# A change to a kernel

A Trainium2 kernel in raw Bass. Each change is traced through the code before it is run; then its result is given, and at the end why.

## The inputs

From the reference program:

~~~python
kernel_name = 'mk_gnn_preln_d2_gnn_r8_32d1f5'
~~~

The reference program's inputs, by name, type and shape:

~~~text
x: float32 [12500, 128]
src: int32 [200000]
dst: int32 [200000]
edge_type_4: int32 [200000]
edge_weight: float32 [200000]
L0_gnn_W1: float32 [4, 128, 128]
L0_gnn_root1: float32 [128, 128]
L0_gnn_b1: float32 [128]
L0_gnn_W2: float32 [4, 128, 128]
L0_gnn_root2: float32 [128, 128]
L0_gnn_b2: float32 [128]
L1_gnn_W: float32 [128, 128]
L1_gnn_b: float32 [128]
~~~

## The kernel

This version passes the check below. Parts that the changes do not touch are left out, as marked.

~~~python
import concourse.bass as bass
from concourse import mybir
from contextlib import ExitStack
P = 128
CG = 4
UG = 4
UC = CG * UG
RING = 4
NSLOT = RING * UC
W = 48
# ... lines 11 to 19 stand in the diff
RANGE_EPS = 1e-8
def build(nc, x, src, dst, etype, weight, W1, root1, b1, W2, root2, b2, W3, b3, out):
    fp32, bf16, i32 = mybir.dt.float32, mybir.dt.bfloat16, mybir.dt.int32
    ALU, ACT, AX = mybir.AluOpType, mybir.ActivationFunctionType, mybir.AxisListType.X
    REDUCE_MAX = bass.bass_isa.ReduceOp.max
    N, D = x.shape
    E = src.shape[0]
    R = W1.shape[0]
    RD = R * D
    NT = -(-N // P)
    last_rows = N - (NT - 1) * P
    ACC = max(NT * P, N + W)
    C = -(-E // P)
    tail_edges = E - (C - 1) * P
    NG = -(-C // CG)
    NU = -(-NG // UG)
    NI = -(-NU // RING)
    NO = NU // SE
    AO = NU // AE
    last_units = NU - (NI - 1) * RING
    last_chunks = C - (NU - 1) * UC
    CT = -(-C // P)
    MB = -(-CT // 4)
# ... lines 43 to 51 stand in the diff
    assert NT % BT == 0 and RING == XR
    assert D == P and RD == 512 and NU == NT and NT % 2 == 0 and last_units == 2 and NI > 4
    assert NG <= 512 and MB >= 4 and CT > 1 and NSLOT <= P and NG == (NU - 1) * UG + 3 and NT % 4 == 2
    table0 = nc.dram_tensor("table0", (N, D), fp32, kind="Internal").ap()
    table1 = nc.dram_tensor("table1", (NT * P, RD), fp32, kind="Internal").ap()
    table2 = nc.dram_tensor("table2", (NT * P, 2 * D), fp32, kind="Internal").ap()
    row_bytes = 4 * D
    in_bytes = [t.rearrange("n d -> (n d)").unsqueeze(0).bitcast(mybir.dt.uint8) for t in (table0, table1, table2)]
    gathered = (table0, table1.rearrange("n (r d) -> (n r) d", d=D), table2.rearrange("n (a d) -> (n a) d", d=D))
    ctx = ExitStack()
    with ctx:
        def sb(name, shape, dt=fp32):
            return ctx.enter_context(nc.sbuf_tensor(name, shape, dt))
# ... lines 65 to 72 stand in the diff
        base_i = sb("base_i", [1, NG], i32)
        first_node = sb("first_node", [P, NU * UG])
        idx = sb("idx", [P, NSLOT], i32)
        rows = sb("rows", [P, NSLOT, D])
        spare = sb("spare", [P, 2, D])
        single_src, single_type = sb("single_src", [NO, P], i32), sb("single_type", [NO, P], i32)
# ... lines 79 to 91 stand in the diff
        tile_T = sb("tile_T", [P, 2, P])
        st = sb("st", [P, 2, RD])
        gagg = st[:, 0, :]
# ... lines 95 to 101 stand in the diff
        zeros = sb("zeros", [P, P])
        row0 = sb("row0", [P, P])
        iota = sb("iota", [P, RD])
# ... lines 105 to 112 left out
        flag = sb("flag", [1, 1], i32)
        gtmp = sb("gtmp", [P, 6])
        bank = [ctx.enter_context(nc.psum_tensor(f"bank{k}", [P, 512], fp32)) for k in range(8)]
        list_ps, first_ps, base_ps, w3_ps, ext_ps, extg_ps = bank[4:8], bank[3], bank[0], bank[5], bank[6], bank[7]
        half_ps, mix_ps, wide_ps, own0_ps, turn_ps = bank[0:4], bank[4], bank[5], bank[6], bank[7]
        own_ps = turn_ps[:, P:2 * P]
        agg_ps, fin_ps, end_ps = bank[0:4], bank[4:6], bank[7]
# ... lines 120 to 126 stand in the diff
        s_cast_a, s_cast_d = sem("s_cast_a"), sem("s_cast_d")
        s_turned = sem("s_turned")
        s_copied_d, s_copied_a = sem("s_copied_d"), sem("s_copied_a")
        s_base, s_base_c = sem("s_base"), sem("s_base_c")
        s_ext, s_ext_t, s_ext_b, s_extg = sem("s_ext"), sem("s_ext_t"), sem("s_ext_b"), sem("s_extg")
        s_flag = sem("s_flag")
        s_w3, s_w3c = sem("s_w3"), sem("s_w3c")
        s_clear = sem("s_clear")
        s_step = sem("s_step")
        s_hold = sem("s_hold")
        s_idx, s_eq, s_window = sem("s_idx"), sem("s_eq"), sem("s_window")
        s_row = [[sem(f"s_row{g}_{k}") for k in range(CG - 1)] for g in range(RING * UG)]
        s_tail = [sem(f"s_tail{k}") for k in range(last_chunks)]
        s_agg, s_acc = sem("s_agg"), sem("s_acc")
        s_begun = sem("s_begun")
        s_single = [[sem(f"s_single{r}{b}") for b in range(2)] for r in range(3)]
        s_single_at = sem("s_single_at")
        s_single_list = sem("s_single_list")
        s_by_act = [sem(f"s_by_act{b}") for b in range(2)]
        s_idx_part, s_agg_part = sem("s_idx_part"), sem("s_agg_part")
        s_stats, s_mv, s_std, s_rstd, s_shift, s_norm, s_tab = (
            sem(n) for n in ("s_stats", "s_mv", "s_std", "s_rstd", "s_shift", "s_norm", "s_tab"))
        s_wide, s_half, s_sums, s_mix = (sem(n) for n in ("s_wide", "s_half", "s_sums", "s_mix"))
        s_hturn, s_hT, s_own0, s_own0_add = (sem(n) for n in ("s_hturn", "s_hT", "s_own0", "s_own0_add"))
        s_prep, s_fin, s_fin_a, s_fin_d = (sem(n) for n in ("s_prep", "s_fin", "s_fin_a", "s_fin_d"))
        s_own, s_own_sb, s_zero = sem("s_own"), sem("s_own_sb"), sem("s_zero")
        s_load = [sem(f"s_load{k}") for k in range(2)]
        s_hload = [sem(f"s_hload{k}") for k in range(2)]
        s_x, s_tabled = [sem(f"s_x{b}") for b in range(NB)], [sem("s_tabled_a"), sem("s_tabled_b")]
        s_stored = [sem("s_stored0"), sem("s_stored1")]
# ... lines 157 to 162 stand in the diff
            eng.wait_ge(s, v)
        def hold(eng, at=None):
            if not isinstance(at, int):
                eng.sem_inc(s_hold)
        def first(b, n):
            return isinstance(b, int) and b < n
# ... lines 169 to 181 left out
        def chunks_of(u):
            return UC if not isinstance(u, int) else min(UC, C - u * UC)
        def group_chunks(u, q):
            return CG if not isinstance(u, int) else min(CG, C - (u * UG + q) * CG)
        def columns(t, n=1):
# ... lines 187 to 229 stand in the diff
        def pairs_of(s):
            return len(range(s, NT // 2, 2))
        def stored_by(r, s, n):
            return 16 * ((0, NT // 2, NT // 2 + pairs_of(s))[r] + n)
# ... lines 234 to 239 left out
        def inner_of(t, s):
            return hT[:, 0, :] if isinstance(t, int) and t == NT - 1 else tile_T[:, s, :]
        def wide_row_of(t, s):
            if isinstance(t, int) and t == NT - 1:
                return sums[:, 0, :, :].rearrange("p g w -> p (g w)")[:, 0:RD]
            return st[:, s, :]
        def agg_of(u, v, q):
# ... lines 247 to 252 stand in the diff
            if b < NB - 1:
                return [(0, BT, P)]
            return [(0, BT - 1, P), (BT - 1, BT, last_rows)]
        ZB = EARLY
        TURNS = (1, 2, 0, 3)
        TABLED = [16 * sum(len(block_parts(b)) for b in bs) for bs in (range(ZB), range(ZB, NB))]
# ... lines 259 to 262 left out
        def _(eng):
            first_edges = src[0:P * P].rearrange("(p e) -> p e", e=P)
            eng.dma_start(first_f.bitcast(i32), first_edges).then_inc(s_first, 16)
# ... lines 266 to 272 left out
            for a, arr in ((1, src), (2, dst), (0, etype), (3, weight)):
                to = lists[a] if arr is weight else lists[a].bitcast(i32)
# ... lines 275 to 288 left out
            def load_pair(to, fr, t, signal):
# ... lines 290 to 293 left out
                else:
                    for k in range(2):
                        n = tile_rows(t + k)
                        eng.dma_start(to[0:n, s + k, :], fr[(t + k) * P:(t + k) * P + n, :]).then_inc(signal[s // 2], 16)
# ... lines 298 to 306 left out
            for to, fr in weights:
                eng.dma_start(to, fr).then_inc(s_weights, 16)
            last = NO * SE * UC * P
            for to, arr in ((single_src, src), (single_type, etype)):
# ... lines 311 to 317 stand in the diff
                for lo, hi, n in block_parts(b):
                    eng.dma_start(table0[(b * BT + lo) * P:(b * BT + hi - 1) * P + n, :].rearrange("(t p) d -> p t d", p=n),
                                  block(b)[0:n, lo:hi, :]).then_inc(s_tabled[b >= ZB], 16)
            for k in range(2):
                eng.wait_ge(s_tabled[k], TABLED[k])
            for t in range(0, XR, 2):
                load_pair(h_rows, table0, t, s_hload)
            def table1_out(t):
                eng.wait_ge(s_fin_a, t + 1)
                eng.dma_start(table1[t * P:(t + 1) * P, :], wide_row_of(t, t % 2)).then_inc(s_stored[t % 2], 16)
# ... lines 328 to 348 left out
            def table_stored(r):
                for s in range(2):
                    eng.wait_ge(s_stored[s], stored_by(r, s, 0))
            def out_pair(t):
                s = t // 2 % 2
                if t < NT - 2:
                    eng.wait_ge(s_fin_d, t + (NT + 2))
                    eng.dma_start(out[t * P:(t + 2) * P, :].rearrange("(a p) d -> p a d", p=P),
                                  st[:, s, 0:2 * D].rearrange("p (a d) -> p a d", a=2)).then_inc(s_stored[s], 16)
                else:
                    for k in range(2):
                        n = tile_rows(t + k)
                        eng.wait_ge(s_fin_d, t + k + (NT + 1))
                        eng.dma_start(out[(t + k) * P:(t + k) * P + n, :], st[0:n, s, k * D:(k + 1) * D]).then_inc(s_stored[s], 16)
                if t + XR < NT:
                    load_x2(t + XR)
            def single_rows(r, j, lo, hi):
                n = single_number(r, j)
                if lo == 0:
# ... lines 368 to 374 stand in the diff
                        else:
                            eng.wait_ge(s_agg, (r0 - 1) * NU + u + 1)
                numbers, table = single_at[r], in_bytes[r]
                to = single_buffer(n).bitcast(mybir.dt.uint8)
                for p in range(lo, hi, OB):
                    found = nc.values_load_multi_w_load_instructions(
                        numbers[j:j + 1, p:p + OB], engines=(mybir.EngineType.SP,), min_val=0,
                        max_val=table.shape[1] - row_bytes,
                        skip_runtime_bounds_check_because="the lists name nodes of the graph alone")[1]
                    for k in range(OB):
                        eng.dma_start(to[p + k:p + k + 1, :], table[0:1, bass.ds(found[k], row_bytes)]
                                      ).then_inc(s_single[r][n % 2], 16)
            def singles(r, u):
                if u < 2:
# ... lines 389 to 397 stand in the diff
                if u > 2:
                    table1_out(u - 3)
                    if u % 2 == 0 and u < NT:
# ... lines 401 to 421 left out
        def _(eng):
# ... lines 423 to 430 left out
            def gather(table, slot, signal):
                eng.indirect_dma_start(
                    out=rows[:, slot, :], out_offset=None, in_=table[:, :],
                    in_offset=bass.IndirectOffsetOnAxis(ap=idx[:, slot:slot + 1], axis=0)).then_inc(signal, 16)
            def gather_unit(table, r, i, v):
# ... lines 436 to 441 left out
                for k in range(chunks_of(u)):
                    if halves and k == HC:
# ... lines 444 to 450 stand in the diff
            eng.wait_ge(s_flag, 1)
            narrow = eng.value_load(flag[0:1, 0:1], min_val=0, max_val=1)
            def table_ready(r):
                if r == 0:
                    for k in range(2):
                        eng.wait_ge(s_tabled[k], TABLED[k])
                else:
                    for s in ((1, 0) if r == 1 else (0, 1)):
                        eng.wait_ge(s_stored[s], stored_by(r, s, 0))
# ... lines 460 to 462 left out
            def general(r):
                table_ready(r)
                with eng.Fori(0, C) as c:
                    eng.wait_ge(s_gidx, c + (r * C + 1))
# ... lines 467 to 479 left out
        def _(eng):
# ... lines 481 to 486 left out
            def table_rows(b, last):
# ... lines 488 to 490 left out
                for lo, hi, n in block_parts(b):
                    for t in range(lo, hi):
                        a = block(b)[0:n, t, :]
                        ins = normalise(a, a, b % 2, t)
# ... lines 495 to 501 left out
            part = lists[0][0:C - full, full:full + P]
# ... lines 503 to 542 left out
            def finish0(t, s, n):
# ... lines 544 to 548 left out
                if t < NT - 1:
                    wait(eng, s_stored[s], n * 16)
                eng.activation(wide_row_of(t, s), wide_of(t)[:, :], ACT.Copy).then_inc(s_fin_a, 1)
            def finish1(t, v, n, events):
# ... lines 553 to 555 left out
                if not isinstance(t, int):
                    eng.wait_ge(s_stored[v // 2], n * 16 + stored_by(1, 0, 0))
                normalise(st[:, v // 2, s * 2 * D:s * 2 * D + D], fin_of(t, s)[:, 0:D], s, 0).then_inc(s_fin_a, 1)
            def finish1_last(events):
                t = NT - 2
                h = t // 2 % 2
                root_of_var(t + events, 0, 2)
# ... lines 563 to 568 stand in the diff
                    eng.activation(sums[:, v % 2, 2 * h:2 * h + w, :].rearrange("p g w -> p (g w)"),
                                   half_ps[v % 2 * 2 + h][:, 0:w * RW], ACT.Copy).then_inc(s_sums, 1)
                def unit(i, v):
                    u = i * RING + v
                    for q in range(UG):
                        n = group_chunks(u, q) if first(u, RING) else 0
# ... lines 575 to 583 left out
                        if n:
                            eng.wait_ge(s_shift, NB + g + 1)
                            for k in range(n):
                                slot = rows[:, v * UC + q * CG + k, :]
                                ins = normalise(slot, slot, p, k)
                            ins.then_inc(s_norm, 1)
                        if q == UG - 1 and u == 0:
# ... lines 591 to 596 stand in the diff
                units(unit)
                sums_out(NU - 1, NU - 1, 0, 2)
                sums_out(NU - 1, NU - 1, 1, NG - (NU - 1) * UG - 2)
                eng.wait_ge(s_acc, NG)
                eng.wait_ge(s_own0_add, NT)
                prep(0, NT - 2, (NT - 2) % 2)
                prep(0, NT - 1, (NT - 1) % 2)
                for t in range(NT - 3, NT):
# ... lines 605 to 645 stand in the diff
                    with eng.Fori(0, C) as c:
                        with eng.Fori(0, NT) as v:
                            event = c * NT + v + 1
                            eng.wait_ge(s_gagg, event)
                            eng.activation(gagg, agg_ps[0][:, :], ACT.Copy).then_inc(s_gagg_sb, 1)
                eng.wait_ge(s_gacc, (r + 1) * C * NT)
# ... lines 652 to 666 left out
            with eng.Else():
                for r in range(3):
                    general(r)
# ... lines 670 to 676 stand in the diff
                return (s_copied_a, t + 1 + (MB if a == 3 else 0)) if a in (0, 3) else (s_copied_d, (a - 1) * MB + t + 1)
            cast = ((s_cast_a, 1), (s_cast_d, 1), (s_cast_d, 2), (s_list[3], 16 * LIST_LOADS))
            for n in range(4 * MB):
                a, t4 = TURNS[n // MB], n % MB
                if n == 3 * MB:
                    eng.wait_ge(s_const_d, N_CONST_D)
                    eng.wait_ge(s_copied_d, 2 * MB)
                    eng.matmul(base_ps[:, 0:NG], row0[:, :], key_col[:, 0:C:CG], start=True, stop=True).then_inc(s_base, 1)
# ... lines 685 to 688 left out
                for t in range(4 * t4, min(4 * t4 + 4, CT)):
                    k = min(P, C - t * P)
                    ins = eng.transpose(list_ps[n % 4][:, (t % 4) * P:(t % 4) * P + k], lists[a][0:k, t * P:(t + 1) * P],
                                        ident[0:k, 0:k])
                ins.then_inc(s_turned, 1)
# ... lines 694 to 705 left out
            def mix(rhs, w):
                for k in range(R):
                    ins = eng.matmul(mix_ps[:, 0:w], W1s[:, k, :], rhs(k), start=(k == 0), stop=(k == R - 1))
# ... lines 709 to 750 left out
            def first_round():
# ... lines 752 to 754 left out
                def unit(i, v):
                    u = i * RING + v
                    for q in range(UG):
                        h = q // 2
                        if q in groups_of(u):
# ... lines 760 to 762 left out
                            for k in range(n):
# ... lines 764 to 773 left out
                                ins = eng.matmul(half_ps[v % 2 * 2 + h][:, q % 2 * RW:(q % 2 + 1) * RW], chunk_rows(0, u, q * CG + k),
                                                 wide[:, v % 2, q * CG + k, :], start=(k == 0), stop=(k == n - 1))
                                if k == 0:
                                    ins.then_inc(s_begun, 1)
                            if q % 2 == 1 or q == groups_of(u)[-1]:
                                ins.then_inc(s_half, 1)
# ... lines 780 to 786 left out
                    if u < NU - 1:
                        own0(u, v % 2)
                        if not first(u, 2):
                            finish0(u - 2, v % 2, (v - 2) % XR)
                units(unit)
                mix_unit(NU - 1, NU - 1, NG - (NU - 1) * UG)
                for t in range(NT - 3, NT):
# ... lines 794 to 799 stand in the diff
                    if u < RING:
                        if r > 1:
                            eng.wait_ge(s_acc, r * NG)
                        eng.wait_ge(s_window, u * 2 + ((r - 1) * 2 * NU + 2))
                    for q in groups_of(u):
# ... lines 805 to 807 left out
                        for k in range(n):
                            slot = v * UC + q * CG + k
                            wait_rows(eng, r, u, q * CG + k)
                            if k == CG - 1 and q == UG - 1 and RING - 1 <= u < NU - 1:
                                eng.wait_ge(s_window, u * 2 + ((r - 1) * 2 * NU + 4))
                            ins = eng.matmul(agg_of(u, v, q)[:, q * W:(q + 1) * W], chunk_rows(r, u, q * CG + k), window[:, slot, :],
                                             start=(k == 0), stop=(k == n - 1))
                            if k == 0:
                                ins.then_inc(s_begun, 1)
                        if q == groups_of(u)[-1]:
                            ins.then_inc(s_agg, 1)
                        if u == NU - 1 and q == LASTQ - 1:
# ... lines 820 to 831 stand in the diff
                    hold(eng)
                    with eng.Fori(0, NT) as v:
                        event = c * NT + v + (r * C * NT + 1)
                        eng.wait_ge(s_gwindow, event)
                        if r == 0:
                            eng.matmul(agg_ps[0][:, :], rows[:, 0, :], gwindow, start=True, stop=True).then_inc(s_gagg, 1)
                            eng.wait_ge(s_gagg_sb, event)
                            mix(lambda k: gagg[:, k * P:(k + 1) * P], P).then_inc(s_gmix, 1)
                        else:
                            eng.matmul(mix_ps[:, 0:P], rows[:, 0, :], gwindow[:, 0:P], start=True, stop=True).then_inc(s_gmix, 1)
# ... lines 842 to 854 left out
            with eng.Else():
                eng.wait_ge(s_clear, 1)
                eng.sem_inc(s_half, 2 * NU)
                eng.sem_inc(s_agg, 2 * NU)
# ... lines 859 to 861 left out
        def _(eng):
            steps = [0]
            def link(ins):
                steps[0] += 1
# ... lines 866 to 872 stand in the diff
            eng.memset(zeros[:, :], 0.0).then_inc(s_const_d, 1)
            eng.memset(row0[0:1, :], 1.0).then_inc(s_const_d, 1)
            eng.wait_ge(s_first_t, 1)
            for u in range(RING):
                eng.tensor_copy(idx[:, u * UC:(u + 1) * UC], first_ps[:, u * UC:(u + 1) * UC]).then_inc(s_idx, 1)
            def mean_and_var(e, p, sources):
                hold(eng, e)
                for k, rows_k in enumerate(sources):
                    ins = eng.bn_stats(stats[0:rows_k.shape[0], p, k, :], rows_k)
                ins.then_inc(s_stats, 1)
                eng.wait_ge(s_stats, e + 1)
                hold(eng, e)
                for k, rows_k in enumerate(sources):
                    n = rows_k.shape[0]
                    ins = eng.bn_aggr(mv[0:n, p, k, :], stats[0:n, p, k, :])
                ins.then_inc(s_mv, 1)
# ... lines 889 to 901 left out
            for a in (1, 2):
                eng.wait_ge(s_list[a], 16 * LIST_LOADS)
                eng.tensor_copy(lists[a][:, 0:full], lists[a][:, 0:full].bitcast(i32))
                part = lists[a][0:C - full, full:full + P]
# ... lines 906 to 963 left out
            eng.tensor_copy(W3T[:, :], w3_ps[:, 0:P])
            eng.tensor_copy(b3row[:, :], w3_ps[:, P:P + D]).then_inc(s_w3c, 1)
# ... lines 966 to 980 stand in the diff
            narrow = eng.value_load(flag[0:1, 0:1], min_val=0, max_val=1)
            def codes():
                link(eng.scalar_tensor_tensor(out=code_col[:, :], in0=src_col[:, :], scalar=float(R), in1=type_col[:, :],
                                              op0=ALU.mult, op1=ALU.add))
            def bases(u, n):
                return nc.values_load_multi_w_load_instructions(
                    base_i[0:1, bass.ds(u * UG, n)], engines=(mybir.EngineType.DVE,), min_val=0, max_val=N - 1,
                    skip_runtime_bounds_check_because="the lists name nodes of the graph alone")[1]
            def add(r, g, base, sums_ps):
                a = acc[:, bass.ds(base, W)]
                if r > 0 or g % UG or g < RING * UG:
                    wait(eng, s_acc, g + r * NG)
                eng.tensor_tensor(a, a, sums_ps, ALU.add).then_inc(s_acc, 1)
# ... lines 994 to 1040 left out
            def take_idx(c, v, n, r=0):
                to, of = idx[:, v * UC:v * UC + n], src_col[:, c:c + n]
# ... lines 1043 to 1047 left out
            def half_idx(u, h, signal):
                eng.wait_ge(s_half, u * 2 + h + 1)
                lo, c = u * UC + h * HC, (u + RING) * UC + h * HC
                eng.tensor_copy(idx[:, lo:lo + HC], src_col[:, c:c + HC]).then_inc(signal, 1)
            def first_round():
# ... lines 1053 to 1065 left out
                def unit(i, v):
                    u = i * RING + v
                    for q in range(UG):
# ... lines 1069 to 1075 left out
                        if n:
# ... lines 1077 to 1085 left out
                            for k in range(n):
                                c = u * UC + (q * CG + k)
                                ins = eng.tensor_scalar(wide[:, v % 2, q * CG + k, :], iota[:, 0:RW], key0[:, bass.ds(c, 1)],
                                                        sw_col[:, bass.ds(c, 1)], ALU.is_equal, ALU.mult)
                            ins.then_inc(s_wide, 1)
# ... lines 1091 to 1096 left out
                        if q == 1 and u > RING and u + RING - 1 < NU:
                            eng.wait_ge(s_half, u * 2)
                            take_idx(u * UC + (RING - 1) * UC, (v - 1) % RING, chunks_of(u + RING - 1))
                        if q == 2 and not first(u, 1):
                            adds(u - 1, v - 1, UG)
                        if q == 3 and not n:
                            eng.wait_ge(s_acc, u * UG)
# ... lines 1104 to 1109 stand in the diff
                    lo, n = h * HC, min(HC, n - h * HC)
                    slots = window[:, v * UC + lo:v * UC + lo + n, :]
                    part = u * 2 + ((r - 1) * 2 * NU + h + 1)
                    wait(eng, s_window, part - 1)
                    eng.tensor_tensor(match_ps[:, 0:n, :], iota_ps.unsqueeze(1).to_broadcast([P, n, W]),
                                      rel[:, bass.ds(c + lo, n)].unsqueeze(2).to_broadcast([P, n, W]),
                                      ALU.is_equal).then_inc(s_eq, 1)
                    eng.wait_ge(s_eq, part)
                    eng.tensor_tensor(slots, match_ps[:, 0:n, :],
                                      wt[:, bass.ds(c + lo, n)].unsqueeze(2).to_broadcast([P, n, W]),
                                      ALU.mult).then_inc(s_window, 1)
                if r == 1:
                    eng.wait_ge(s_half, 2 * NU)
# ... lines 1123 to 1130 left out
                def unit(i, v):
# ... lines 1132 to 1134 left out
                    c = u * UC + RING * UC
                    if r == 2 and u > 1 and u % 2 == 0:
                        stored_out(u - 2)
# ... lines 1138 to 1145 stand in the diff
                        eng.wait_ge(s_agg_part, r)
                    if ahead:
                        take_idx(c, v, n, r)
                    for q in groups_of(u):
                        if u == NU - 1 and q == LASTQ:
                            eng.wait_ge(s_agg, r * NU)
                        add(r, u * UG + q, base[q], agg_of(u, v, q)[:, q * W:(q + 1) * W])
# ... lines 1153 to 1166 left out
            def general(r):
# ... lines 1168 to 1175 left out
                with eng.Fori(0, C) as c:
                    start, at, wt, ty, ok, key = (gtmp[:, k:k + 1] for k in range(6))
# ... lines 1178 to 1182 left out
                    with eng.Fori(0, NT) as v:
                        event = c * NT + v + (r * C * NT + 1)
                        so_far = done + v * per + pre
# ... lines 1186 to 1242 left out
~~~

## The check

Each version is built for the chip and then run in the instruction-level simulator with its race detector on. The run must end, and the outputs must be finite and agree with the reference within bounds. A version can fail by a data race, a semaphore race, a deadlock, NaN or inf, wrong values, a read of memory that it has not written, or a refusal by the build. The simulator fills memory that was never written with NaN and refuses most reads of bytes that still belong to an earlier tile. The race detector takes semaphore waits and drains, with what follows from them, as order. Queue order serves between TensorE's matmuls and transposes, except in the row-tile case below; on another engine it does not order a compute instruction's write after an earlier compute instruction's read, whatever the distance. It also counts as data races, when nothing orders them, two engines on one PSUM bank and 32-partition quadrant, reads included; two matmuls from different row tiles of one tiling mode into one bank and quadrant; and two Pool instructions in which different Q7 cores both read or both write the same 16 partitions, the cores being counted from each operand's start partition. A wait on an engine's compute instruction covers its earlier compute instructions. Most reads of SBUF or PSUM bytes last written under another tensor's name are refused, padding included.

## Change 1, to the kernel above

~~~diff
--- before.py
+++ after.py
@@ -11,9 +11,12 @@
 XR = 4
 BT = 7
 EARLY = 6
-OB = 8
-SE = 4
-AE = 8
+OB = 16
+SE = 3
+AE = 4
+AF = (3, 1)
+CF = 2
+SF = (3, 0, 0)
 LEAD = 2
 SETTLED = 12
 LN_EPS = 1e-5
@@ -43,9 +46,10 @@
     RW = R * W
     NB = NT // BT
     RAW = RING * UG
-    SK = UC - CG
+    SK, AK, DK = UC - CG, UC - 2 * CG, CG
     LASTQ = NG - (NU - 1) * UG - 1
     WIN = max(2 * UC * RW, 4 * CT * P)
+    SHARED = NT * P + NSLOT * W
     full = (CT - 1) * P
     rest = C - full - 1
     LIST_LOADS = (CT > 1) + (rest > 0) + 1 + (tail_edges < P)
@@ -65,8 +69,11 @@
         def sem(name):
             return ctx.enter_context(nc.semaphore(name))
         acc = sb("acc", [P, ACC])
-        src_col, code_col = sb("src_col", [P, C], i32), sb("code_col", [P, C], i32)
-        key_col, rel, key0 = sb("key_col", [P, C]), sb("rel", [P, C]), sb("key0", [P, C])
+        src_col, rel = sb("src_col", [P, C], i32), sb("rel", [P, C])
+        shared = sb("shared", [P, SHARED])
+        nodes = shared[:, 0:NT * P]
+        code_col = shared[:, 0:C].bitcast(i32)
+        key_col, key0 = shared[:, C:2 * C], shared[:, 2 * C:3 * C]
         type_col = sb("type_col", [P, C], bf16)
         w_col, sw_col = sb("w_col", [P, C]), sb("sw_col", [P, C])
         base_f = sb("base_f", [P, NG])
@@ -79,13 +86,14 @@
         spare_a = sb("spare_a", [P, 2, D])
         act_src, act_type = sb("act_src", [AO, P], i32), sb("act_type", [AO, P], i32)
         act_at = [sb(f"act_at{r}", [AO, P], i32) for r in range(2)]
+        col_src = [sb(f"col_src{k}", [NO, P], i32) for k in range(SE)]
         single_at = [sb(f"single_at{r}", [NO, P], i32) for r in range(3)]
-        win = sb("win", [P, WIN])
+        win = shared[:, SHARED - WIN:SHARED]
         wide = win[:, 0:2 * UC * RW].rearrange("p (a c w) -> p a c w", a=2, w=RW)
-        window = win[:, 0:NSLOT * W].rearrange("p (s w) -> p s w", w=W)
+        window = shared[:, NT * P:SHARED].rearrange("p (s w) -> p s w", w=W)
         gwindow = win[:, 0:RD]
         lists = [win[:, a * CT * P:(a + 1) * CT * P] for a in range(4)]
-        sums = sb("sums", [P, 2, UG, RW])
+        sums = shared[:, 3 * C:3 * C + 2 * UG * RW].rearrange("p (a g w) -> p a g w", a=2, g=UG)
         x_rows = sb("x_rows", [P, XR, D])
         h_rows = sb("h_rows", [P, XR, D])
         hT = sb("hT", [P, 2, P])
@@ -95,7 +103,9 @@
         first_f = st[:, 1, 0:P]
         W1s, W2s = sb("W1s", [P, R, D]), sb("W2s", [P, R, D])
         W3s, W3T = sb("W3s", [P, D]), sb("W3T", [P, D])
+        spare_d = hT
         root1s, root2s = sb("root1s", [P, D]), sb("root2s", [P, D])
+        cols = W1s
         b1s, b2s = sb("b1s", [P, 1]), sb("b2s", [P, 1])
         b3z, b3row = sb("b3z", [P, D]), sb("b3row", [P, D])
         ident = sb("ident", [P, P])
@@ -120,7 +130,7 @@
         HC = UC // 2
         iota_ps = bank[6][:, 0:W]
         match_ps = bank[6][:, 64:64 + HC * W].rearrange("p (c w) -> p c w", w=W)
-        s_first, s_first_f, s_first_t = sem("s_first"), sem("s_first_f"), sem("s_first_t")
+        s_first, s_first_t = sem("s_first"), sem("s_first_t")
         s_list = [sem(f"s_list{k}") for k in range(4)]
         s_weights = sem("s_weights")
         s_const, s_const_d = sem("s_const"), sem("s_const_d")
@@ -157,6 +167,9 @@
         s_gidx, s_grow = sem("s_gidx"), sem("s_grow")
         s_gs, s_gwindow, s_gagg, s_gagg_sb, s_gmix, s_gacc = (
             sem(n) for n in ("s_gs", "s_gwindow", "s_gagg", "s_gagg_sb", "s_gmix", "s_gacc"))
+        s_node_turn, s_node_T = s_gidx, s_grow
+        s_cols_a, s_turn_a, s_rows_a = s_gs, s_gwindow, s_gagg
+        s_cols_d, s_turn_d, s_rows_d = s_gagg_sb, s_gmix, s_gacc
         def wait(eng, s, v):
             if isinstance(v, int) and v <= 0:
                 return
@@ -187,43 +200,60 @@
             return acc[:, bass.ds(t * P, n * P)]
         def rows_signal(u, k):
             return s_tail[k] if u == NU - 1 else s_row[u % RING * UG + k // CG][min(k % CG, CG - 2)]
-        def by_sp(r, u):
-            return u % SE == SE - 1 and (r > 0 or u >= SE)
-        def is_single(r, u, k=SK):
-            return k == SK and (by_sp(r, u) or by_act(r, u))
-        def by_act(r, u):
-            return r > 0 and u % AE == 1 and AE < u < AO * AE
-        def act_number(r, u):
-            return (r - 1) * (AO - 1) + u // AE - 1
+        def by_sp(r, u, k):
+            return k == SK and u % SE == SE - 1 and SF[r] <= u // SE < NO
+        def by_act(r, u, k):
+            return r < 2 and k == AK and u % AE == 1 and AF[r] <= u // AE < AO
+        def col_of_act(r, u, k):
+            return r == 2 and k == AK and u % SE < SE - 1 and CF <= u // SE < NO
+        def col_of_dve(r, u, k):
+            return r == 2 and k == DK and u % SE == SE - 1 and CF <= u // SE < NO
+        def act_cols(u):
+            return (u // SE - CF) * (SE - 1) + u % SE
+        def dve_cols(u):
+            return u // SE - CF
+        def fetched(r, u, k):
+            return by_sp(r, u, k) or by_act(r, u, k) or col_of_act(r, u, k) or col_of_dve(r, u, k)
+        def act_number(r, j):
+            return (0, AO - AF[0])[r] + j - AF[r]
+        def act_buffer(r, u):
+            return act_number(r, u // AE) % 2
         def single_number(r, j):
-            return r * NO + j - 1
+            return sum(NO - SF[p] for p in range(r)) + j - SF[r]
         def single_buffer(n):
             return spare[:, n % 2, :]
-        def single_gathers(r, u):
+        def gathers_so_far(r, u, k):
             units_so_far = [(p, w) for p in range(r + 1) for w in range(u % RING, NU - 1 if p < r else u + 1, RING)]
-            return 16 * sum(not is_single(p, w) for p, w in units_so_far)
+            return 16 * sum(not fetched(p, w, k) for p, w in units_so_far)
         def wait_rows(eng, r, u, k):
             if u == NU - 1:
                 eng.wait_ge(s_tail[k], 16 * (r + 1))
-            elif is_single(r, u, k) and by_act(r, u):
-                n = act_number(r, u)
-                eng.wait_ge(s_by_act[n % 2], 16 * P * (n // 2 + 1))
-            elif is_single(r, u, k):
+            elif by_act(r, u, k):
+                eng.wait_ge(s_by_act[act_buffer(r, u)], 16 * P * (act_number(r, u // AE) // 2 + 1))
+            elif by_sp(r, u, k):
                 n = single_number(r, u // SE)
-                so_far = len(range(n, single_number(r, 0 if r else 1) - 1, -2))
+                so_far = len(range(n, single_number(r, SF[r]) - 1, -2))
                 eng.wait_ge(s_single[r][n % 2], 16 * P * so_far)
-            elif k == SK:
-                eng.wait_ge(rows_signal(u, k), single_gathers(r, u))
+            elif col_of_act(r, u, k):
+                eng.wait_ge(s_rows_a, act_cols(u) + 1)
+            elif col_of_dve(r, u, k):
+                eng.wait_ge(s_rows_d, dve_cols(u) + 1)
+            elif k in (SK, AK, DK):
+                eng.wait_ge(rows_signal(u, k), gathers_so_far(r, u, k))
             elif k % CG < CG - 1:
                 v = u % RING
                 per_round = NI if v < last_units - 1 else NI - 1
                 both = 2 if k % CG == CG - 2 else 1
                 eng.wait_ge(s_row[v * UG + k // CG][k % CG], 16 * both * (r * per_round + u // RING + 1))
         def chunk_rows(r, u, k):
-            if is_single(r, u, k) and by_act(r, u):
-                return spare_a[:, act_number(r, u) % 2, :]
-            if is_single(r, u, k):
+            if by_act(r, u, k):
+                return spare_a[:, act_buffer(r, u), :]
+            if by_sp(r, u, k):
                 return single_buffer(single_number(r, u // SE))
+            if col_of_act(r, u, k):
+                return spare_a[:, act_cols(u) % 2, :]
+            if col_of_dve(r, u, k):
+                return spare_d[:, dve_cols(u) % 2, :]
             return rows[:, u % RING * UC + k, :]
         def paced(r, u, k):
             return k % CG == 1 and (r > 0 or u >= SETTLED)
@@ -247,6 +277,12 @@
             return agg_ps[v + 1] if u == NU - 1 and q == LASTQ else agg_ps[v]
         def wide_of(t):
             return half_ps[t - (NT - 2)] if isinstance(t, int) and t >= NT - 2 else wide_ps
+        def node_ps(t):
+            return bank[7][:, P:2 * P]
+        def cols_ps():
+            return bank[7][:, P:2 * P]
+        def node_rows(t):
+            return st[:, t % XR // 2, t % 2 * 2 * D:t % 2 * 2 * D + D]
         def block(b):
             return acc[:, b * BT * P:(b + 1) * BT * P].rearrange("p (t d) -> p t d", d=D)
         def block_parts(b):
@@ -311,7 +347,10 @@
                 eng.dma_start(to[:, :], arr[0:last].rearrange("(j c e) -> j c e", c=SE * UC, e=P)[:, (SE - 1) * UC + SK, :]
                               ).then_inc(s_single_list, 16)
             for to, arr in ((act_src, src), (act_type, etype)):
-                eng.dma_start(to[:, :], arr[0:AO * AE * UC * P].rearrange("(j c e) -> j c e", c=AE * UC, e=P)[:, UC + SK, :]
+                eng.dma_start(to[:, :], arr[0:AO * AE * UC * P].rearrange("(j c e) -> j c e", c=AE * UC, e=P)[:, UC + AK, :]
+                              ).then_inc(s_single_list, 16)
+            for k in range(SE):
+                eng.dma_start(col_src[k][:, :], src[0:last].rearrange("(j c e) -> j c e", c=SE * UC, e=P)[:, k * UC + (AK if k < SE - 1 else DK), :]
                               ).then_inc(s_single_list, 16)
             for b in range(NB):
                 eng.wait_ge(s_tab, b + 1)
@@ -368,7 +407,7 @@
                     if n == 0:
                         eng.wait_ge(s_single_at, 7)
                     elif n > 1:
-                        r0, j0 = divmod(n - 1, NO)
+                        r0, j0 = [(p, i) for p in range(r + 1) for i in range(SF[p], NO if p < r else j)][-2]
                         u = j0 * SE + SE - 1
                         if r0 == 0:
                             eng.wait_ge(s_half, 2 * u + 2)
@@ -389,9 +428,10 @@
                     if r > 0:
                         single_rows(r, 0, u * P // 2, (u + 1) * P // 2)
                 else:
-                    j, part = divmod(u + 2, SE)
-                    if 0 < j < NO:
-                        single_rows(r, j, part * P // SE, (part + 1) * P // SE)
+                    j, part = divmod(u + 1, SE)
+                    if max(SF[r], 1) <= j < NO:
+                        lo, hi = (p * (P // OB) // SE * OB for p in (part, part + 1))
+                        single_rows(r, j, lo, hi)
             for u in range(NU):
                 if u % 2 == 0 and 2 <= u < NT - 2:
                     next_h(u - 1)
@@ -444,7 +484,7 @@
                         eng.wait_ge(s_idx, u + 1)
                     if paced(r, u, k):
                         eng.wait_ge(s_begun, u * UG + k // CG + (r * NG + 1 - LEAD))
-                    if not is_single(r, u, k):
+                    if not fetched(r, u, k):
                         gather(table, v * UC + k, rows_signal(u, k))
             for v in range(RING):
                 gather_unit(x, 0, 0, v)
@@ -563,6 +603,35 @@
                 eng.wait_ge(s_shift, t + (events + 1))
                 for k in range(2):
                     normalise(st[:, h, k * 2 * D:k * 2 * D + D], fin_of(t + k, k)[:, 0:D], 0, k).then_inc(s_fin_a, 1)
+            def act_rows(r, u, lo, hi):
+                j, part = divmod(u + AE - 1, AE)
+                if r > 1 or not AF[r] <= j < AO:
+                    return
+                n, b = act_number(r, j), act_buffer(r, j * AE + 1)
+                if part == 0 and lo == 0:
+                    if j == AF[r]:
+                        eng.wait_ge(s_single_at, 7)
+                        for s in range(2):
+                            if r == 0:
+                                eng.wait_ge(s_tabled[s], TABLED[s])
+                            else:
+                                eng.wait_ge(s_stored[s], stored_by(r, s, 0))
+                    before = [(p, i) for p in range(r + 1) for i in range(AF[p], AO if p < r else j)]
+                    if len(before) > 1:
+                        p, i = before[-2]
+                        if p == 0:
+                            eng.wait_ge(s_half, 2 * (i * AE + 1) + 2)
+                        else:
+                            eng.wait_ge(s_agg, (p - 1) * NU + i * AE + 2)
+                table = in_bytes[r]
+                for e in range(part * P // AE + lo, part * P // AE + hi, OB):
+                    found = nc.values_load_multi_w_load_instructions(
+                        act_at[r][j:j + 1, e:e + OB], engines=(mybir.EngineType.Activation,), min_val=0,
+                        max_val=table.shape[1] - row_bytes,
+                        skip_runtime_bounds_check_because="the lists name nodes of the graph alone")[1]
+                    for k in range(OB):
+                        eng.dma_start(spare_a[e + k:e + k + 1, b, :].bitcast(mybir.dt.uint8),
+                                      table[0:1, bass.ds(found[k], row_bytes)]).then_inc(s_by_act[b], 16)
             def first_round():
                 def sums_out(u, v, h, w):
                     eng.wait_ge(s_half, u * 2 + (h + 1))
@@ -591,6 +660,8 @@
                             own_turned(u, v % 2)
                         if q == 2 and u == 1:
                             clear_early()
+                        if q % 2 == 1:
+                            act_rows(0, u, q // 2 * OB, (q // 2 + 1) * OB)
                         if q == UG - 1 and not first(u, 2):
                             eng.wait_ge(s_acc, u * UG)
                             prep(0, u - 2, v % 2)
@@ -605,41 +676,63 @@
                     wide_out(t, t % 2, t // 2)
                 for t in range(NT - 3, NT):
                     own_out(t)
-            def act_rows(r, u):
-                j, part = divmod(u + AE - 1, AE)
-                if not 0 < j < AO:
+            def nodes_out(t):
+                eng.wait_ge(s_node_turn, t + 1)
+                eng.activation(nodes[:, t * P:(t + 1) * P], node_ps(t), ACT.Copy).then_inc(s_node_T, 1)
+            def columns_in(j, k, lo, hi):
+                if not CF <= j < NO:
                     return
-                n = act_number(r, j * AE + 1)
-                if part == 0:
-                    if j == 1:
-                        eng.wait_ge(s_single_at, 7)
-                        for s in range(2):
-                            eng.wait_ge(s_stored[s], stored_by(r, s, 0))
-                    if n > 1:
-                        r0, j0 = divmod(n - 2, AO - 1)
-                        eng.wait_ge(s_agg, r0 * NU + (j0 + 1) * AE + 2)
-                table = in_bytes[r]
-                for p in range(part * P // AE, (part + 1) * P // AE, OB):
-                    found = nc.values_load_multi_w_load_instructions(
-                        act_at[r - 1][j:j + 1, p:p + OB], engines=(mybir.EngineType.Activation,), min_val=0,
-                        max_val=table.shape[1] - row_bytes,
+                n = act_cols(j * SE + k)
+                if lo == 0:
+                    if n == 0:
+                        eng.wait_ge(s_node_T, NT)
+                    wait(eng, s_turn_a, n - 1)
+                for b in range(lo, hi):
+                    at = nc.values_load_multi_w_load_instructions(
+                        col_src[k][j:j + 1, b * OB:(b + 1) * OB], engines=(mybir.EngineType.Activation,), min_val=0, max_val=N - 1,
                         skip_runtime_bounds_check_because="the lists name nodes of the graph alone")[1]
-                    for k in range(OB):
-                        eng.dma_start(spare_a[p + k:p + k + 1, n % 2, :].bitcast(mybir.dt.uint8),
-                                      table[0:1, bass.ds(found[k], row_bytes)]).then_inc(s_by_act[n % 2], 16)
+                    for e in range(OB):
+                        ins = eng.activation(cols[:, k, b * OB + e:b * OB + e + 1], nodes[:, bass.ds(at[e], 1)], ACT.Copy)
+                if hi == P // OB:
+                    ins.then_inc(s_cols_a, 1)
+            def columns_turned(u):
+                if not col_of_act(2, u, AK):
+                    return
+                n = act_cols(u)
+                if n > 1:
+                    eng.wait_ge(s_agg, NU + u - SE + 1)
+                eng.wait_ge(s_turn_a, n + 1)
+                eng.activation(spare_a[:, n % 2, :], cols_ps(), ACT.Copy).then_inc(s_rows_a, 1)
+            def column_blocks(u):
+                if u % SE == 2:
+                    columns_in(u // SE + 2, 0, 0, 5)
+                elif u % SE == 0:
+                    columns_in(u // SE + 1, 0, 5, 8)
+                    columns_in(u // SE + 1, 1, 0, 3)
+                else:
+                    columns_in(u // SE + 1, 1, 3, 8)
+                columns_turned(u + 2)
             def fast(r):
                 def unit(i, v):
                     u = i * RING + v
+                    if r == 1 and not first(u, 4):
+                        nodes_out(u - 4)
+                    act_rows(r, u, 0, P // AE)
                     if r == 1 and not first(u, 2):
                         finish1(u - 2, (u - 2) % XR, (u - 2) // XR, NB + RAW)
                     if not first(u, 1):
                         eng.wait_ge(s_acc, u * UG + (r * NG + UG) if not isinstance(u, int) else r * NG + min(u * UG + UG, NG))
                         prep(r, u - 1, (v - 1) % 2)
-                    act_rows(r, u)
+                    if r == 2:
+                        column_blocks(u)
                 units(unit)
                 prep(r, NT - 1, (NT - 1) % 2)
                 if r == 1:
+                    nodes_out(NT - 4)
+                    nodes_out(NT - 3)
                     finish1_last(NB + RAW)
+                    nodes_out(NT - 2)
+                    nodes_out(NT - 1)
             def general(r):
                 if r == 0:
                     clear_early()
@@ -670,7 +763,7 @@
         @program.tensor
         def _(eng):
             eng.wait_ge(s_const, 2)
-            eng.wait_ge(s_first_f, 1)
+            eng.wait_ge(s_first, 17)
             eng.transpose(first_ps[:, 0:P], first_f, ident[:, :]).then_inc(s_first_t, 1)
             def copied(n):
                 a, t = TURNS[n // MB], n % MB
@@ -794,6 +887,20 @@
                     wide_in(t, t % 2)
                 for t in range(NT - 3, NT):
                     own_in(t, t % 2, t % XR)
+            def turn_nodes(t):
+                eng.wait_ge(s_fin_a, 2 * NT if t >= NT - 2 else NT + t + 1)
+                wait(eng, s_node_T, t)
+                eng.transpose(node_ps(t), node_rows(t), ident[:, :]).then_inc(s_node_turn, 1)
+            def turn_act(n):
+                wait(eng, s_rows_a, n)
+                if n % 2 == 0:
+                    wait(eng, s_rows_d, n // 2)
+                eng.wait_ge(s_cols_a, n + 1)
+                eng.transpose(cols_ps(), cols[:, n % 2, :], ident[:, :]).then_inc(s_turn_a, 1)
+            def turn_dve(n):
+                eng.wait_ge(s_rows_a, 2 * n + 2)
+                eng.wait_ge(s_cols_d, n + 1)
+                eng.transpose(cols_ps(), cols[:, 2 + n % 2, :], ident[:, :]).then_inc(s_turn_d, 1)
             def fast(r):
                 def unit(i, v):
                     u = i * RING + v
@@ -820,12 +927,24 @@
                             ins.then_inc(s_agg_part, 1)
                         if q == 1 and not first(u, 2):
                             finish(r, u - 2, v % 2)
+                        if q == 2 and col_of_act(r, u + 2, AK):
+                            turn_act(act_cols(u + 2))
+                        if q == 2 and col_of_dve(r, u + 2, DK):
+                            turn_dve(dve_cols(u + 2))
+                        if q == 2 and r == 1 and not first(u, 3):
+                            turn_nodes(u - 3)
                 if r == 1:
                     eng.wait_ge(s_sums, 2 * NU)
                     eng.wait_ge(s_fin_a, NT)
                 units(unit)
+                if r == 1:
+                    turn_nodes(NT - 3)
+                    eng.wait_ge(s_node_T, NT - 2)
                 for t in range(NT - 2, NT):
                     finish(r, t, t % 2)
+                if r == 1:
+                    turn_nodes(NT - 2)
+                    turn_nodes(NT - 1)
             def general(r):
                 with eng.Fori(0, C) as c:
                     eng.wait_ge(s_grow, c * 16 + (r * C * 16 + 16))
@@ -866,7 +985,7 @@
                 ins.then_inc(s_step, 1)
                 eng.wait_ge(s_step, steps[0])
             eng.wait_ge(s_first, 16)
-            eng.tensor_copy(first_f, first_f.bitcast(i32)).then_inc(s_first_f, 1)
+            eng.tensor_copy(first_f, first_f.bitcast(i32)).then_inc(s_first, 1)
             link(eng.memset(row0[:, :], 0.0))
             link(eng.memset(b3z[:, :], 0.0))
             eng.memset(eps[:, :], LN_EPS).then_inc(s_const_d, 1)
@@ -966,15 +1085,15 @@
             def clear_rest():
                 eng.wait_ge(s_tabled[1], TABLED[1])
                 eng.memset(acc[:, ZB * BT * P:ACC], 0.0).then_inc(s_zero, 1)
-            eng.wait_ge(s_single_list, 64)
+            eng.wait_ge(s_single_list, 64 + 16 * SE)
             eng.tensor_scalar(single_at[0][:, :], single_src[:, :], float(row_bytes), None, ALU.mult).then_inc(s_single_at, 1)
             eng.tensor_scalar(single_at[2][:, :], single_src[:, :], float(2 * row_bytes), None, ALU.mult).then_inc(s_single_at, 1)
             eng.tensor_scalar(single_at[1][:, :], single_type[:, :], float(row_bytes), None, ALU.mult).then_inc(s_single_at, 1)
-            eng.tensor_scalar(act_at[1][:, :], act_src[:, :], float(2 * row_bytes), None, ALU.mult).then_inc(s_single_at, 1)
-            eng.tensor_scalar(act_at[0][:, :], act_type[:, :], float(row_bytes), None, ALU.mult).then_inc(s_single_at, 1)
+            eng.tensor_scalar(act_at[0][:, :], act_src[:, :], float(row_bytes), None, ALU.mult).then_inc(s_single_at, 1)
+            eng.tensor_scalar(act_at[1][:, :], act_type[:, :], float(row_bytes), None, ALU.mult).then_inc(s_single_at, 1)
             eng.wait_ge(s_single_at, 5)
-            eng.scalar_tensor_tensor(out=act_at[0][:, :], in0=act_src[:, :], scalar=float(R * row_bytes),
-                                     in1=act_at[0][:, :], op0=ALU.mult, op1=ALU.add).then_inc(s_single_at, 1)
+            eng.scalar_tensor_tensor(out=act_at[1][:, :], in0=act_src[:, :], scalar=float(R * row_bytes),
+                                     in1=act_at[1][:, :], op0=ALU.mult, op1=ALU.add).then_inc(s_single_at, 1)
             eng.scalar_tensor_tensor(out=single_at[1][:, :], in0=single_src[:, :], scalar=float(R * row_bytes),
                                      in1=single_at[1][:, :], op0=ALU.mult, op1=ALU.add).then_inc(s_single_at, 1)
             eng.wait_ge(s_flag, 1)
@@ -1104,6 +1223,32 @@
                             add_own0(u - 1)
                 units(unit)
                 adds(NU - 1, NU - 1, NG - (NU - 1) * UG)
+            def columns_in(u, lo, hi):
+                j = (u + 3 - u % SE) // SE
+                if not CF <= j < NO:
+                    return
+                n = dve_cols(j * SE)
+                if u % SE == 0 and lo == 0:
+                    if n == 0:
+                        eng.wait_ge(s_node_T, NT)
+                    wait(eng, s_turn_d, n - 1)
+                for b in range(u % SE * 3 + lo, min(u % SE * 3 + hi, P // OB)):
+                    at = nc.values_load_multi_w_load_instructions(
+                        col_src[SE - 1][j:j + 1, b * OB:(b + 1) * OB], engines=(mybir.EngineType.DVE,), min_val=0, max_val=N - 1,
+                        skip_runtime_bounds_check_because="the lists name nodes of the graph alone")[1]
+                    for e in range(OB):
+                        ins = eng.tensor_scalar(cols[:, 2 + n % 2, b * OB + e:b * OB + e + 1], nodes[:, bass.ds(at[e], 1)],
+                                                1.0, None, ALU.mult)
+                if u % SE == SE - 1 and hi == 3:
+                    ins.then_inc(s_cols_d, 1)
+            def columns_turned(u):
+                if not col_of_dve(2, u, DK):
+                    return
+                n = dve_cols(u)
+                if n > 1:
+                    eng.wait_ge(s_agg, NU + u - 2 * SE + 1)
+                eng.wait_ge(s_turn_d, n + 1)
+                eng.tensor_copy(spare_d[:, n % 2, :], cols_ps()).then_inc(s_rows_d, 1)
             def fast(r):
                 wt = sw_col if r < 2 else w_col
                 def weigh(c, v, h, n, u):
@@ -1138,8 +1283,13 @@
                     elif r == 2 and u > 0:
                         loaded_x2(u - 1)
                     base = bases(u, len(groups_of(u)))
+                    if r == 2:
+                        columns_in(u, 0, 1)
                     if not first(u, 2):
                         finish(u - 2, (u - 2) % XR, (u - 2) // XR)
+                    if r == 2:
+                        columns_in(u, 1, 3)
+                        columns_turned(u + 2)
                     if u < NU - 1:
                         eng.wait_ge(s_agg, u + ((r - 1) * NU + 1))
                     else:
~~~

### Trace

1. Hunks in order.
- Constants: OB 16, SE 3, AE 4, AF, CF, SF.
- AK=8, DK=4, SHARED.
- `shared` now holds nodes, code_col, key_col, key0, sums, win and window.
- act/col lists are added, `spare_d = hT`, `cols = W1s`.
- s_first_f is folded into s_first, and the s_g* semaphores get second names.
- by_sp, by_act, col_of_* and the waits are rewritten.
- node_ps and cols_ps are bank 7 columns 128..255.
- SP list loads, SP singles and the Pool gather condition change.
- ACT: act_rows in rounds 0 and 1, nodes_out, columns.
- PE: turn_nodes, turn_act, turn_dve.
- DVE: s_first increment, act_at, columns.

2. Sizes. The asserts (NT%7==0, NT%4==2, MB>=4, NG=4(NU-1)+3<=512) allow NT=98 or 126. Taking 98: NG=391, NO=32, AO=24, NI=25. C is 1561..1564; 1563 is used. SHARED=12544+3072=15616 words. WIN=max(6144, 4*13*128=6656), so win is 8960..15615. code/key/key0 end at 4689 and sums at 6225. Nothing live together in round 0 overlaps. Window is 12544..15615, clear of nodes 0..12543.

3. Space. Words removed (three C columns, win, sums) come to 51524 B; added are 62464 B for shared and 1536 B for col_src. The printed tensors sum to: acc 50192, src_col+rel 12504, shared 62464, type_col 3126, w/sw 12504, base_f/base_i/first_node 4696, idx 256, rows 32768, spares and lists 8192, x/h rows 4096, hT/tile_T 2048, st 4096, weights 6144, b 8, b3 1024, ident 512, zeros/row0 1024, iota 2048. The total is 207702 B. The Trainium skill's SBUF page gives about 208 KiB, leaving about 5,100 B. Lines 105 to 112 are left out; they would hold stats, mv and similar small tensors. Tight, with no overflow shown.

4. s_first. The DMA gives 16, DVE waits 16 and then adds 1, and PE waits 17. Could 17 be met otherwise? Only the sum of both reaches it. Closed.

5. List loads. s_single_list counts 2+2+3 loads = 112, matching `64 + 16 * SE` = 112. Bounds: 32*48*128=196608 and 24*64*128=196608 edges, below E. The single column is 44 of 48; act is 24 of 64; the col ones are 8, 24, 36. s_single_at still reaches 7, and the two combining ops wait 5, which covers act_type's product. Offsets above 2^24 are multiples of 512, exact in fp32.

6. SP singles. `divmod(u + 1, SE)`: cuts are 0, 8//3*16=32, 16//3*16=80, 128, all multiples of 16. Round 0 starts at j=3: u=8,9,10 for unit 11, past the table0 waits. In rounds 1 and 2, j=0 is filled in halves at u=0,1 for unit 2. The last is j=31: u=92,93,94 for unit 95. The list `[-2]` names number n-2, the same buffer, and waits its s_half or s_agg. Wait counts go up to 16*128*16=32768 per semaphore, and s_by_act reaches 22*2048=45056. Whether a semaphore may count that high remains a small risk.

7. act_rows. Target unit 4j+1, parts at u=4j-3..4j. Round 0 issues 16 rows at q=1 and 16 at q=3; round 1 issues 32 per unit: 128 each. Round 0 numbers are 0..20 (j=3..23), and round 1 continues at 21. For n=2 (j=5, u=17), before[-2]=(0,3), wait s_half 28: unit 13 done. For round 1 j=3: (1,1), s_agg 6: unit 5 done, ACT at u=9. Table ready: s_tabled at u=9, s_stored at round 1 u=1. No wait looks forward.

8. Gather counts. For k in 4, 8, 12 the signal is column 0 of its group, used by that chunk alone. gathers_so_far counts the same `fetched` test that Pool skips. The last unit uses s_tail, and fetched units end at 95. Round 0 fetches begin at 11, after the units normalised from x. Closed.

9. nodes writes in round 1. nodes_out(0) comes at u=4 and overwrites code_col; t=36.. overwrites sums, t>=70 wide. Is sums still a DMA source for `wide_row_of(NT - 1)`? ACT waited both s_stored totals at u=1. PE's reads of wide and sums and DVE's reads of key0 precede increments ACT has waited (s_acc in round 1). Does take_idx in round 1 read code_col? It prints `of` as src_col; its remaining lines are left out, so this cannot be settled. src_col and rel are outside shared.

10. Node transposes. PE unit u, q=2: turn_nodes(u-3), waiting s_fin_a NT+u-2, given by ACT unit u-1, which needs PE unit u-1 q=1 only. ACT unit u waits s_node_turn u-3, from PE unit u-1. st slot reuse: finish1(u-2) replaces t=u-6, already transposed. node_rows(t) matches finish1's slot: t%4//2 and t%2. Tail: PE turns 94 in unit 97 (q=2 exists there), then 95, waits s_node_T 96, does finish 96 and 97, then turns 96 and 97 after s_fin_a 196. ACT has nodes_out(94), (95), finish1_last, (96), (97). No cycle, and end_ps shares bank 7 only after ACT has emptied it.

11. Round 2 ACT columns. For j=2: u=2 blocks 0..4 of k=0; u=3 blocks 5..7 and k=1 0..2; u=4 3..7. s_cols_a is 1 at u=3 and 2 at u=4. The first waits s_node_T 98, covering ACT's own writes and PE's last use of W1s. Rewriting cols for n waits s_turn_a n-1, meaning transpose n-2 is done.

12. DVE columns. Blocks 0, 1-2 at u=3; 3-5 at u=4; 6, 7 at u=5, where hi=3 raises s_cols_d. Is `ins` set there? Range(7, 8) is not empty, so yes.

13. Cycle test. PE unit 4 q=2 turns unit 6 with s_cols_a 1; ACT u=4 copies it. PE unit 5 turns 7 with s_rows_a 1, s_cols_a 2; ACT u=5 copies it. PE unit 6 turns 8 with s_rows_a 2, s_cols_d 1; DVE u=6 copies it before waiting on unit 6's s_agg. PE unit 6 needs window and index made in DVE unit 2, and ACT prep(4) from u=5. PE unit 7 turns 9 with s_rows_d 1, s_cols_a 3 (ACT u=6, needing adds of unit 6). It moves. The last is unit 95 at u=93.

14. Bank 7 in round 2. turn_act(2m) waits s_rows_a 2m and s_rows_d m; turn_act(2m+1) waits s_rows_a 2m+1; turn_dve(m) waits s_rows_a 2m+2. Each reader is done before PE writes. Final end_ps use follows wait_rows of unit 95. Buffers: unit 9 reuses spare_a[0] after s_agg NU+7 (unit 6); unit 14 reuses spare_d[0] after NU+9 (unit 8). Closed.

15. Legality and values. ACT Copy and DVE multiply by 1.0 on [128,1] fp32 SBUF are legal; the PSUM copies are fp32 and on ACT or DVE. The first half of table2's row equals the transposed st row, so column src is the row the gather would fetch. Loading 16 values at a time needs more registers, whose allocation is not printed.

16. Weighing. No fault follows from the printed lines. Left are the unseen take_idx lines, 5 KB of space, and semaphore and register capacity. The riskiest new access is the overwrite of shared by nodes_out, closed for sums by `eng.wait_ge(s_stored[s], stored_by(r, s, 0))`. The forecast is a pass.

Verdict before the run: it passes the check (chance of passing: 77 in 100).

### Result

The version passed the check. It also gave the right result on a Trainium2 chip.

## Why change 1 passed

A near version failed with a data race:

~~~text
PsumBankConflict: PSUM bank conflict (core 0): Activation READ(bank7) and the earlier PE WRITE(bank7) both use PSUM bank 7, partitions 0-31, and nothing orders them: the earlier instruction is PE instruction #4257 and engine Activation is only synchronized with PE instructions through #4256.
Prior Instruction I-134866 :  PE Matmult wait:S[s_grow]>=93 out=[dt.float32@bank7_set+128:[[512, 128], [1, 128]]] in=[dt.float32@ident_set:[[128, 128], [1, 128]], dt.float32@st_set+512:[[1024, 128], [1, 128]]] start_tensor_calc=True stop_tensor_calc=True is_transpose=True tile_size=(128, 128) tile_position=(0, 0)  update:S[s_gidx]++1
[cut]
~~~

From that version to this one (the hunks that bear on the fault; 5 others are left out):

~~~diff
--- before.py
+++ after.py
@@ -279,7 +279,7 @@
             return half_ps[t - (NT - 2)] if isinstance(t, int) and t >= NT - 2 else wide_ps
         def node_ps(t):
-            return bank[7][:, (1 + t % 2) * P:(2 + t % 2) * P]
-        def cols_ps(k):
-            return bank[7][:, (1 + k) * P:(2 + k) * P]
+            return bank[7][:, P:2 * P]
+        def cols_ps():
+            return bank[7][:, P:2 * P]
         def node_rows(t):
             return st[:, t % XR // 2, t % 2 * 2 * D:t % 2 * 2 * D + D]
@@ -889,15 +889,17 @@
                     own_in(t, t % 2, t % XR)
             def turn_nodes(t):
-                eng.wait_ge(s_fin_a, NT + t + 1)
-                wait(eng, s_node_T, t - 1)
+                eng.wait_ge(s_fin_a, 2 * NT if t >= NT - 2 else NT + t + 1)
+                wait(eng, s_node_T, t)
                 eng.transpose(node_ps(t), node_rows(t), ident[:, :]).then_inc(s_node_turn, 1)
             def turn_act(n):
-                wait(eng, s_rows_a, n - 1)
+                wait(eng, s_rows_a, n)
+                if n % 2 == 0:
+                    wait(eng, s_rows_d, n // 2)
                 eng.wait_ge(s_cols_a, n + 1)
-                eng.transpose(cols_ps(n % 2), cols[:, n % 2, :], ident[:, :]).then_inc(s_turn_a, 1)
+                eng.transpose(cols_ps(), cols[:, n % 2, :], ident[:, :]).then_inc(s_turn_a, 1)
             def turn_dve(n):
-                wait(eng, s_rows_d, n)
+                eng.wait_ge(s_rows_a, 2 * n + 2)
                 eng.wait_ge(s_cols_d, n + 1)
-                eng.transpose(cols_ps(2), cols[:, 2 + n % 2, :], ident[:, :]).then_inc(s_turn_d, 1)
+                eng.transpose(cols_ps(), cols[:, 2 + n % 2, :], ident[:, :]).then_inc(s_turn_d, 1)
             def fast(r):
                 def unit(i, v):
@@ -938,4 +940,5 @@
                 if r == 1:
                     turn_nodes(NT - 3)
+                    eng.wait_ge(s_node_T, NT - 2)
                 for t in range(NT - 2, NT):
                     finish(r, t, t % 2)
~~~

The easiest place to break is PSUM bank 7 in round 1, where PE transposes node rows while ACT copies them out.

The near version used two 128-column ranges, starting at `(1 + t % 2) * P`, and let PE run one ahead with `wait(eng, s_node_T, t - 1)`. Its message shows the PE transpose I-134866 waiting `S[s_grow]>=93`. `s_node_T` is `s_grow`, so t = 94, written at `bank7_set+128`. The count 93 covers the copies of nodes 0 to 92, so ACT's copy of node 93 from the other range could still be running. ACT was synchronized only through PE #4256, while the write was #4257. The message names no ACT instruction, so that this read was `nodes_out(93)` is likely.

Separate columns do not help. The message and the Trainium skill's PSUM page agree that the unit of conflict is a bank and a 32-partition quadrant, reads included.

In the passing version `wait(eng, s_node_T, t)` makes PE wait until every earlier node has been copied. `eng.wait_ge(s_node_T, NT - 2)` does the same before the last two finishes. In round 2, `turn_act` waits for all earlier ACT copies and, at even n, for the DVE copies. `turn_dve` waits `s_rows_a` at 2n + 2. Each of these copies out of bank 7 is therefore done before PE's next transpose there.

The trace in hindsight. The forecast was right. Step 14 closed bank 7 correctly for round 2. For round 1, step 10 tested progress and the tail, but never quoted `wait(eng, s_node_T, t)`, the line the near version lacked. Step 16 ranked the `shared` overwrite as riskiest instead.

Step 10 is false in "needs PE unit u-1 q=1 only": ACT unit u-1 first runs `nodes_out(u - 5)`, which waits for the transpose in PE unit u-2. That one is earlier, so no cycle follows.

Step 3 lacked lines 105 to 112. Its sum of the printed tensors also omits `flag` and `gtmp`, 28 B together. Step 1 is wrong that act lists are added: `act_src`, `act_type` and `act_at` were there before, and only the `col_src` lists are new. Steps 9, 13 and 15 rested partly on left-out lines or unprinted register allocation. The pass settles the doubts about space, registers, `take_idx` and semaphore counts for this build, and the chip result was also right.

To carry over. When a change adds PE writes to a PSUM bank that ACT or DVE reads, check that each write waits for every earlier read of that bank and quadrant; double-buffering by columns inside one bank gives no protection.
